# A change to a kernel

A Trainium2 kernel in raw Bass. Each change is traced through the code before it is run; then its result is given, and at the end why.

## The inputs

From the reference program:

~~~python
kernel_name = 'mk_decoder_preln_d1_seqx_r8_7954e2'
~~~

The reference program's inputs, by name, type and shape:

~~~text
x: float32 [32, 64, 128]
ctx_1024: float32 [32, 64, 128]
mask_Bx1xS2_bk0: bool [32, 1, 64]
L0_attn_wq: float32 [8, 128, 64]
L0_attn_wk: float32 [8, 128, 64]
L0_attn_wv: float32 [8, 128, 64]
L0_attn_wo: float32 [8, 64, 128]
L0_attn_w_lr: float32 [128, 2]
L0_attn_w_target: float32 [128, 128]
L0_attn_w_gates: float32 [128, 8]
L0_attn_rms_w: float32 [128]
L0_xattn_W_out: float32 [128, 128]
L0_xattn_scale: float32 []
L0_xattn_log_C: float32 []
L0_ffn_ln_gamma: float32 [128]
L0_ffn_ln_beta: float32 [128]
L0_ffn_router_w: float32 [8, 128]
L0_ffn_gate_up_w: float32 [8, 512, 128]
L0_ffn_down_w: float32 [8, 128, 256]
~~~

## The kernel

This version passes the check below. Parts that the changes do not touch are left out, as marked.

~~~python
from contextlib import ExitStack
import concourse.bass as bass
import numpy as np
from concourse import mybir
ALU = mybir.AluOpType
ACT = mybir.ActivationFunctionType
F32 = mybir.dt.float32
BF16 = mybir.dt.bfloat16
I32 = mybir.dt.int32
U8 = mybir.dt.uint8
AX_X = mybir.AxisListType.X
P = 128
BATCH, S, D = 32, 64, 128
TOK = BATCH * S
NT = TOK // P
H, DH = 8, 64
# ... lines 17 to 76 left out
def decoder_layer(nc, x, ctx, ctxT, mask, wq, wk, wv, wo, small, woutT, guT, downT, consts,
# ... lines 78 to 80 left out
    with ExitStack() as stack:
        def sb(name, shape, dt=F32):
            return stack.enter_context(nc.sbuf_tensor(name, shape, dt))
        def sem(name):
            return stack.enter_context(nc.semaphore(name))
# ... lines 86 to 117 left out
        res_all = sb("res_all", [P, NT, D])
        def several(name, shape, dt=F32, n=BUFS):
            t = sb(name, [shape[0], n] + shape[1:], dt)
            return [t[:, k] for k in range(n)]
# ... lines 122 to 127 left out
        t_sb = several("t_sb", [P, D])
        tT_sb = several("tT_sb", [P, P])
        qT_sb = several("qT_sb", [P, NJ, P])
        k_sb = several("k_sb", [P, NJ, P])
        v_sb = several("v_sb", [P, 2, NJ, DH])
        egate = several("egate", [P, H])
        rowmax = several("rowmax", [P, H])
        probs = several("probs", [P, H, S])
        den = several("den", [P, H])
        fac = several("fac", [P, H])
        pT_sb = several("pT_sb", [P, NJ, P])
        oT_sb = several("oT_sb", [P, 2, NJ // 2, P])
        x1_sb = several("x1_sb", [P, D], n=ROWS)
        stat1 = several("stat1", [P, 6])
        mv1 = several("mv1", [P, 2])
        var1 = several("var1", [P, 1])
        rstd1 = several("rstd1", [P, 1])
        xq_sb = several("xq_sb", [P, D])
        qbd = sb("qbd", [P, HG, P])
        vcb = several("vcb", [P, XH, 2, XC])
        etanh = sb("etanh", [P, XH * S])
        ex_sb = several("ex_sb", [P, XH, S])
        rden = several("rden", [P, HH, 2])
        a_sb = several("a_sb", [P, 2, HH, XD])
        aT_sb = several("aT_sb", [P, 2, S])
        norm_w = sb("norm_w", [P, 2, D])
        x2_sb = several("x2_sb", [P, D], n=ROWS)
        stat2 = several("stat2", [P, 6])
        mv2 = several("mv2", [P, 2])
# ... lines 157 to 163 stand in the diff
        nmax = sb("nmax", [P, 4])
        elog = several("elog", [P, 2, E], n=2)
        esum = several("esum", [P, 2], n=2)
        esum1 = sb("esum1", [P, 2])
        einv = sb("einv", [P, 2])
        pr0 = sb("pr0", [P, 2, E])
        pr1 = sb("pr1", [P, 2, E])
        pr2 = sb("pr2", [P, 2, E])
        top = sb("top", [P, 2, TOPK])
# ... lines 173 to 181 left out
        slot_i = several("slot_i", [P, 2 * TOPK], I32, n=2)
# ... lines 183 to 212 left out
        t_turned, tT_ready = sem("t_turned"), sem("tT_ready")
        q_done, k_done, v_done, gate_done = sem("q_done"), sem("k_done"), sem("v_done"), sem("gate_done")
        qT_ready, k_ready, v_ready = sem("qT_ready"), sem("k_ready"), sem("v_ready")
        egate_ready, s_done, max_ready, shifted, probs_ready = (
            sem("egate_ready"), sem("s_done"), sem("max_ready"), sem("shifted"), sem("probs_ready"))
# ... lines 218 to 221 left out
        x1_ready, x1_stat, x1_mean, x1_var, x1_rstd, xq_ready = (
            sem("x1_ready"), sem("x1_stat"), sem("x1_mean"), sem("x1_var"), sem("x1_rstd"),
            sem("xq_ready"))
        xq_turned, qbd_ready, xs_done, tanh_ready, ex_ready, vcb_ready = (
            sem("xq_turned"), sem("qbd_ready"), sem("xs_done"), sem("tanh_ready"), sem("ex_ready"),
            sem("vcb_ready"))
        ca_done, rden_ready, a_ready, a_turned, aT_ready, x2_done = (
            sem("ca_done"), sem("rden_ready"), sem("a_ready"), sem("a_turned"), sem("aT_ready"),
            sem("x2_done"))
# ... lines 231 to 238 stand in the diff
        both_ready, rank_done, place_ready, at_place, slot_sum, slot_ready = (
            sem("both_ready"), sem("rank_done"), sem("place_ready"), sem("at_place"),
            sem("slot_sum"), sem("slot_ready"))
        pay_ready, extras_ready = sem("pay_ready"), sem("extras_ready")
        swap_ready, row_ready = sem("swap_ready"), sem("row_ready")
        turn_step, turns_ready = sem("turn_step"), sem("turns_ready")
        scattered = [sem("scattered0"), sem("scattered1")]
        total_ready = sem("total_ready")
        count_done, table_step, table_done, table_ready = (
# ... lines 248 to 293 left out
        def after(eng, semaphore, tile):
            if isinstance(tile, int) and tile < 0:
                return
            eng.wait_ge(semaphore, tile + 1)
        def picks(t, n):
            return t // 2 * PICK_STEPS + n + 1
        def settle(eng):
            eng.nop(nofuse=True)
# ... lines 302 to 304 left out
        def has(i, lag):
            return 0 <= i - lag < NT
        def pair_at(i, lag):
            return has(i, lag) and (i - lag) % 2 == 0
        def at(t3, i):
            return t3[:, bass.ds(i, 1), :].rearrange("p a b -> p (a b)")
        def last(t):
            return min(t, NT - 1)
# ... lines 313 to 323 left out
        def store_sums(eng, parts):
            o_v = out.rearrange("(t p) d -> p t d", p=P)
            for n in parts:
                lo, hi = PARTS[n]
                eng.wait_ge(sum_step, len(PARTS) + n + 1)
                eng.dma_start(o_v[:, lo:hi, :], res_all[:, lo:hi, :]).then_inc(stored, 16)
        block = stack.enter_context(nc.Block())
        @block.sync
        def _(sp):
# ... lines 333 to 367 left out
            def load_job(j):
# ... lines 369 to 377 left out
                if (j if j < EARLY else j - EARLY) % LOOK == 0:
                    settle(sp)
# ... lines 380 to 385 left out
                x = nc.s_assert_within(
                    x, 0, E - 1, skip_runtime_bounds_check_because="of the starts, those past the "
                    "last expert's region are under twice its size")
# ... lines 389 to 410 left out
            store_sums(sp, (0, 2, 4))
            for k in range(RING):
                sp.wait_ge(y_out[k], 16 * len(range(k, JOBS, RING)))
            sp.wait_ge(stored, 16 * len(PARTS))
        @block.tensor
        def _(pe):
            def mm(o, l, r, start=True, stop=True, **kw):
                return pe.matmul(o, lhsT=l, rhs=r, start=start, stop=stop, **kw)
            def turn_t(t):
# ... lines 420 to 425 stand in the diff
                if t == 0:
                    pe.wait_ge(l_wk, 16)
                after(pe, tT_ready, t)
                after(pe, k_ready, t - 1)
                after(pe, oT_ready, t - 2)
                for j in range(NJ):
                    ins = mm(ko_bank[:, j * P:(j + 1) * P], wk_sb[:, j * P:(j + 1) * P],
                             tT_sb[t % BUFS])
                ins.then_inc(k_done, 1)
# ... lines 435 to 453 left out
                                 wv_sb[:, r * 256:(r + 1) * 256])
                ins.then_inc(v_done, 1)
            def spread_norm():
                pe.wait_ge(l_c, 16)
                pe.wait_ge(l_small, 16)
                for n in range(2):
                    ins = mm(few_bank[:, n * D:(n + 1) * D], vecs[:, n + 1:n + 2].broadcast_to([P, P]),
                             ident)
                ins.then_inc(norm_done, 1)
# ... lines 463 to 469 stand in the diff
                ins.then_inc(gate_done, 1)
            def scores(t):
                if t == 0:
                    pe.wait_ge(bcst_ready, 1)
                after(pe, qT_ready, t)
                after(pe, k_ready, t)
                after(pe, shifted, t - 1)
                after(pe, x1_ready, t - 2)
# ... lines 478 to 492 left out
            def turn_p(t):
# ... lines 494 to 498 left out
                settle(pe)
# ... lines 500 to 503 left out
            def attend(t):
                after(pe, pT_ready, t)
                after(pe, v_ready, t)
                after(pe, k_ready, last(t + 1))
                if not has(t + 1, 0):
                    after(pe, oT_ready, t - 1)
                settle(pe)
# ... lines 511 to 519 left out
            def project_o(t):
# ... lines 521 to 523 left out
                after(pe, shifted, last(t + 1))
# ... lines 525 to 538 left out
            def cross_scores(t):
# ... lines 540 to 542 left out
                after(pe, pT_ready, last(t + 1))
                after(pe, v_ready, last(t + 1))
                after(pe, a_ready, t - 1)
                after(pe, tanh_ready, t - 1)
                after(pe, shifted, last(t + 2))
                after(pe, oT_ready, last(t + 1))
                settle(pe)
# ... lines 550 to 556 left out
                ins.then_inc(xs_done, 1)
            def cross_attend(t):
                after(pe, ex_ready, t)
                after(pe, vcb_ready, t)
                for h in range(XH):
                    ins = mm(quad[(h % 2) * 64:(h % 2) * 64 + 64, 2,
                                  (h // 2) * 2 * XC:(h // 2 + 1) * 2 * XC],
                             ex_sb[t % BUFS][:, h, :],
                             vcb[t % BUFS][:, h].rearrange("p b c -> p (b c)"))
# ... lines 566 to 572 stand in the diff
                             ident).then_inc(a_turned, 1)
            def cross_project(t):
                after(pe, aT_ready, t)
                after(pe, qbd_ready, last(t + 1))
                if not has(t + 1, 0):
                    after(pe, logit_ready, t - 1)
                settle(pe)
                for r in range(2):
                    for b in range(2):
                        rows = slice(b * 64, b * 64 + 64)
                        ins = mm(few_bank[b * S:(b + 1) * S, 0:D], aT_sb[t % BUFS][rows, r, :],
                                 woutT_sb[rows, r, :], start=(r == 0), stop=(r == 1),
                                 skip_group_check=True)
                ins.then_inc(x2_done, 1)
            def turn_xn(t):
                after(pe, xn_ready, t)
                after(pe, tT_ready, last(t + 4))
                if not has(t + 4, 0):
                    after(pe, egate_ready, last(t + 3))
                after(pe, aT_ready, t)
                pe.transpose(tr_ps, xn_sb[t % ROWS], ident).then_inc(xn_turned, 1)
            def route(t):
                after(pe, xnT_ready, t)
# ... lines 596 to 601 left out
                ins.then_inc(logit_done, 1)
            def rank(t):
                if t == 0:
                    pe.wait_ge(zeroed, 5)
                after(pe, both_ready, t + 1)
                after(pe, total_ready, t - 1)
                after(pe, x2_ready, last(t + 2))
                after(pe, logit_ready, t + 1)
                for n in range(2):
                    mm(rank_ps[:, n], before_b, both_b[:, n], stop=False)
                    if n == 1:
                        mm(rank_ps[:, n], ones_b, both_b[:, 0], start=False, stop=False)
                    mm(rank_ps[:, n], ones_b, total_b[:, 0], start=False, stop=False)
                    ins = mm(rank_ps[:, n], ones_b, total_b[:, 1], start=False)
                ins.then_inc(rank_done, 2)
            def keep_warm(n, dst):
                for _ in range(n):
                    mm(dst, warm[:, 0:P], warm[:, :])
# ... lines 620 to 633 stand in the diff
                    project_o(i - 1)
                if i == -1:
                    keep_warm(2, quad[:, 3])
# ... lines 637 to 650 stand in the diff
                    route(i - 3)
                if i == 0:
                    keep_warm(2, quad[:, 2])
                    spread_norm()
                if has(i, 0):
                    turn_p(i)
                if has(i, 2):
                    turn_a(i - 2)
                if has(i, 1):
# ... lines 660 to 681 left out
            def turn_table():
                pe.wait_ge(table_step, TABLE_STEPS + 1)
                after(pe, xnT_ready, NT - 1)
# ... lines 685 to 718 left out
            def down(j):
                if j == 0:
                    pe.wait_ge(l_down, 16)
                    after(pe, a_ready, NT - 1)
                if j == 1:
                    after(pe, tanh_ready, NT - 1)
                after(pe, y_ready, j - 2)
                after(pe, hid_ready, j)
                e = experts.pop(j)
                for f in range(2):
                    ins = mm(y_ps[j % 2], hidT[j % 4][:, f * P:(f + 1) * P],
# ... lines 730 to 736 stand in the diff
            project_o(14)
            turn_xn(12)
            cross_attend(13)
            project_v(15)
            count_early()
            rank(10)
            turn_p(15)
            pe.wait_ge(early_step, 1)
            route(12)
# ... lines 746 to 748 left out
            cross_project(13)
# ... lines 750 to 759 left out
            cross_project(14)
# ... lines 761 to 765 left out
            rank(12)
            turn_a(15)
            route(14)
            cross_project(15)
# ... lines 770 to 782 left out
            rank(14)
# ... lines 784 to 825 left out
        def _(act):
# ... lines 827 to 834 left out
            def turn_t(t):
# ... lines 836 to 838 left out
                nc.scalar.activation(tT_sb[t % BUFS], tr_ps, ACT.Copy,
                                     scale=vecs[:, 0:1]).then_inc(tT_ready, 1)
# ... lines 841 to 846 left out
            def gates(t):
                after(act, gate_done, t)
                nc.scalar.activation(egate[t % BUFS], gate_ps, ACT.Exp,
                                     scale=-1.0).then_inc(egate_ready, 1)
# ... lines 851 to 853 left out
            def softmax(t):
                after(act, shifted, t)
                nc.scalar.activation(probs[t % BUFS], probs[t % BUFS], ACT.Exp,
                                     scale=float(DH ** -0.5)).then_inc(probs_ready, 1)
# ... lines 858 to 863 left out
            def cross_tanh(t):
# ... lines 865 to 868 left out
                nc.scalar.activation(etanh[:, :].rearrange("p (g x) -> p g x", g=4), xs_ps, ACT.Tanh,
                                     scale=xscale[:, 0:1]).then_inc(tanh_ready, 1)
            def cross_exp(t):
                after(act, tanh_ready, t)
                nc.scalar.activation(ex_sb[t % BUFS].rearrange("p h q -> p (h q)"), etanh[:, :],
                                     ACT.Exp, scale=xscale[:, 1:2]).then_inc(ex_ready, 1)
            def turn_a(t):
                after(act, a_turned, t)
                copy(aT_sb[t % BUFS].rearrange("p r q -> p (r q)"), tr_ps).then_inc(aT_ready, 1)
            def turn_xn(t):
                after(act, xn_turned, t)
                nc.scalar.activation(xnT_sb[t % BUFS], tr_ps, ACT.Identity, bias=vecs[:, 2:3],
                                     scale=vecs[:, 1:2]).then_inc(xnT_ready, 1)
            def keep_norm():
# ... lines 883 to 888 stand in the diff
                if t >= 4 and n == 0:
                    act.wait_ge(picked, picks(t - 4, 2))
                nc.scalar.activation(elog[k][:, n], logit[:, t % 4], ACT.Exp, bias=nmax[:, t % 4:t % 4 + 1],
                                     accum_out=esum[k][:, n:n + 1]).then_inc(elog_ready, 1)
            def step(i):
                if has(i, 0):
                    evacuate_k(i)
                if has(i, 4):
                    turn_xn(i - 4)
                if has(i, 0):
                    evacuate_q(i)
                if i == 1:
                    keep_norm()
                if has(i, 1):
                    evacuate_v(i - 1)
                    turn_p(i - 1)
                if has(i, 3):
                    turn_a(i - 3)
                if has(i, 4):
                    router_exp(i - 4)
                if has(i, 0):
                    gates(i)
                if has(i, 1):
                    turn_o(i - 1)
                if has(i, -1):
                    turn_t(i + 1)
                if has(i, 0):
                    softmax(i)
# ... lines 917 to 922 stand in the diff
                nc.scalar.activation(jsilu[j % 4][:, :], gu_ps[j % 3][:, 0:F],
                                     ACT.Silu).then_inc(jsilu_ready, 1)
            def turn_g(j):
                after(act, g_turned, j)
                after(act, gu_done, j - 3)
                copy(gT_sb[j % 3][:, :], gT_ps).then_inc(gT_ready, 1)
            def take_y(j):
                k = j % RING
                after(act, y_done, j)
                act.wait_ge(y_out[k], 16 * (j // RING))
                if j == FULL - 2:
                    after(act, y_ready, j - 1)
                copy(y_sb[k][:, :], y_ps[j % 2]).then_inc(y_ready, 1)
            evacuate_q(15)
            turn_xn(11)
            evacuate_k(15)
            evacuate_v(14)
            router_exp(11)
            turn_a(12)
            turn_p(14)
            turn_o(14)
            softmax(15)
# ... lines 945 to 950 stand in the diff
            turn_a(13)
            turn_o(15)
            cross_tanh(14)
            cross_exp(14)
            turn_xn(13)
# ... lines 956 to 965 stand in the diff
            turn_xn(15)
            router_exp(14)
            router_exp(15)
# ... lines 969 to 975 stand in the diff
            gate(4)
            turn_g(6)
            turn_g(7)
            gate(5)
            gate(6)
            turn_g(8)
            gate(7)
            gate(8)
            turn_g(9)
# ... lines 985 to 1005 left out
        def _(dve):
            def aggregate(mv, st, st_ready, mv_ready, t):
                after(dve, st_ready, t)
                settle(dve)
                nc.vector.bn_aggr(mv, st).then_inc(mv_ready, 1)
            def x_statistics(first, stop):
# ... lines 1012 to 1018 left out
                nc.vector.tensor_scalar(var_a[:, first:stop], mv_a[:, first:stop, 1], 1.0 + RMS_EPS,
                                        RMS_EPS * LN_EPS, ALU.mult, ALU.add).then_inc(a_var, 1)
            def normalize(t):
                dve.wait_ge(a_rstd, group_of(t, XSTATS) + 1)
                after(dve, t_turned, t - BUFS)
                nc.vector.tensor_scalar(t_sb[t % BUFS], x_all[:, t], mv_a[:, t, 0:1], rstd_a[:, t:t + 1],
                                        ALU.subtract, ALU.mult).then_inc(t_ready, 1)
# ... lines 1026 to 1029 left out
            def shift(t):
                after(dve, max_ready, t)
                nc.vector.tensor_tensor(
                    probs[t % BUFS].rearrange("p (j a) k -> p a j k", a=2), s_ps,
                    rowmax[t % BUFS].rearrange("p (a j) -> p a j", a=2).unsqueeze(3).broadcast_to(
                        [P, 2, NJ, S]), ALU.subtract).then_inc(shifted, 1)
            def sum_probs(t):
                after(dve, probs_ready, t)
                nc.vector.tensor_reduce(den[t % BUFS], probs[t % BUFS], AX_X, ALU.add).then_inc(den_ready, 1)
            def factor(t):
                after(dve, den_ready, t)
                after(dve, egate_ready, t)
                nc.vector.scalar_tensor_tensor(out=den[t % BUFS], in0=egate[t % BUFS], scalar=1.0, in1=den[t % BUFS],
                                               op0=ALU.add, op1=ALU.mult).then_inc(fac_sum, 1)
# ... lines 1044 to 1046 left out
            def weigh(t):
                after(dve, fac_ready, t)
                nc.vector.tensor_tensor(probs[t % BUFS], probs[t % BUFS], fac[t % BUFS].unsqueeze(2).broadcast_to([P, H, S]),
                                        ALU.mult).then_inc(weighed, 1)
            def residual1(t):
                after(dve, wo_done, t)
                nc.vector.tensor_tensor(x1_sb[t % ROWS], sw_bank[:, 0:D], x_all[:, t],
                                        ALU.add).then_inc(x1_ready, 1)
            def take_x1_stats(t):
                after(dve, x1_ready, t)
                nc.vector.bn_stats(stat1[t % BUFS], x1_sb[t % ROWS]).then_inc(x1_stat, 1)
            def take_x1_mean(t):
                aggregate(mv1[t % BUFS], stat1[t % BUFS], x1_stat, x1_mean, t)
            def x1_variance(t):
                after(dve, x1_mean, t)
                nc.vector.tensor_scalar(var1[t % BUFS], mv1[t % BUFS][:, 1:2], LN_EPS, None,
                                        ALU.add).then_inc(x1_var, 1)
            def cross_query(t):
                after(dve, x1_rstd, t)
                nc.vector.tensor_scalar(xq_sb[t % BUFS], x1_sb[t % ROWS], mv1[t % BUFS][:, 0:1], rstd1[t % BUFS][:, 0:1],
                                        ALU.subtract, ALU.mult).then_inc(xq_ready, 1)
            def spread_query(t):
                after(dve, xq_turned, t)
                after(dve, xs_done, t - 1)
                nc.vector.tensor_tensor(
                    qbd[:, :, :], few_bank[:, 0:P].unsqueeze(1).broadcast_to([P, HG, P]),
                    cst[:, C_HEAD:C_HEAD + HG].unsqueeze(2).broadcast_to([P, HG, P]),
                    ALU.mult).then_inc(qbd_ready, 1)
# ... lines 1075 to 1077 left out
            def cross_weigh(t):
                after(dve, rden_ready, t)
                for b in range(2):
                    ins = nc.vector.tensor_tensor(
                        a_sb[t % BUFS][:, b], ca_ps[:, :, b, 0:XD],
                        rden[t % BUFS][:, :, b:b + 1].broadcast_to([P, HH, XD]), ALU.mult)
                ins.then_inc(a_ready, 1)
            def residual2(t):
                after(dve, x2_done, t)
                after(dve, res_ready, t - ROWS)
                nc.vector.tensor_tensor(x2_sb[t % ROWS], few_bank[:, 0:D], x1_sb[t % ROWS], ALU.add).then_inc(x2_ready, 1)
            def take_x2_stats(t):
# ... lines 1090 to 1095 stand in the diff
                nc.vector.tensor_scalar(var2[t % BUFS][:, 0:1], mv2[t % BUFS][:, 1:2], LN_EPS, None, ALU.add)
                nc.vector.tensor_scalar(var2[t % BUFS][:, 1:2], mv2[t % BUFS][:, 1:2], 1.0 + LN_EPS,
                                        LN_EPS * LN_EPS, ALU.mult, ALU.add).then_inc(x2_var, 1)
            def norm_x(t):
                after(dve, x2_rstd, t)
# ... lines 1101 to 1109 stand in the diff
                                        ALU.min).then_inc(logit_ready, 1)
            def max_logit(t):
                after(dve, logit_ready, t)
                nc.vector.tensor_reduce(nmax[:, t % 4:t % 4 + 1], logit[:, t % 4], AX_X, ALU.max,
                                        negate=True).then_inc(nmax_ready, 1)
            rev2 = rev.unsqueeze(1).broadcast_to([P, 2, E])
            def choose(t, n):
                if n == 0:
                    after(dve, elog_ready, t + 1)
                    ins = nc.vector.tensor_scalar(esum1[:, :], esum[t // 2 % 2], ROUTER_EPS, None, ALU.add)
# ... lines 1120 to 1129 left out
                elif n == 2:
                    ins = nc.vector.tensor_tensor(
                        pr0[:, :, :], elog[t // 2 % 2],
                        einv[:, :].unsqueeze(2).broadcast_to([P, 2, E]), ALU.mult)
# ... lines 1134 to 1136 left out
                elif n == 9:
                    ins = nc.vector.scalar_tensor_tensor(
                        out=pr2[:, :, :], in0=onehot[:, :, 0], scalar=-4.0, in1=pr1[:, :, :],
                        op0=ALU.mult, op1=ALU.add)
                elif n > 0:
# ... lines 1142 to 1149 left out
                    elif m == 2:
                        ins = nc.vector.tensor_tensor(first[:, k], largest[:, k], rev2, ALU.mult)
# ... lines 1152 to 1158 left out
            def chosen(t):
# ... lines 1160 to 1162 left out
                nc.vector.tensor_tensor(both_b[:, :, :], onehot[:, :, 0], onehot[:, :, 1],
                                        ALU.add).then_inc(both_ready, 2)
# ... lines 1165 to 1174 left out
            def row_number(t):
# ... lines 1176 to 1181 left out
                for c in range(TOPK):
                    ins = nc.vector.scalar_tensor_tensor(
                        out=row_f[:, :, c], in0=swap[:, :], scalar=float(TOK * (1 - 2 * c)),
                        in1=rows_sb[:, t:t + 2, c], op0=ALU.mult, op1=ALU.add)
                ins.then_inc(row_ready, 2)
            def add_total(t):
# ... lines 1188 to 1191 left out
                nc.vector.tensor_tensor(total_b[:, :, :], total_b[:, :, :], both_b[:, :, :],
                                        ALU.add).then_inc(total_ready, 2)
            def place_rows(t, n):
                if n == 0:
                    after(dve, rank_done, t + 1)
                    nc.vector.tensor_tensor(
                        place[:, :, :], rank_ps,
                        cst[:, C_BASE:C_BASE + E].unsqueeze(1).broadcast_to([P, 2, E]),
                        ALU.add).then_inc(place_ready, 2)
                elif n == 1:
                    after(dve, place_ready, t + 1)
                    for k in range(TOPK):
                        ins = nc.vector.tensor_tensor(scratch[:, :, k], onehot[:, :, k],
                                                      place[:, :, :], ALU.mult)
                    ins.then_inc(at_place, 2)
                elif n == 2:
                    after(dve, at_place, t + 1)
                    nc.vector.tensor_reduce(slot_f[:, :, :], scratch[:, :, :, :], AX_X,
                                            ALU.add).then_inc(slot_sum, 2)
# ... lines 1211 to 1218 left out
            def prepare(i):
                if i == XSTEPS[0]:
                    x_statistics(*XSTATS[0])
                if i == 0:
# ... lines 1223 to 1225 left out
                    nc.vector.tensor_scalar(xscale[:, 0:1], scal[:, 0:1], float(1 / np.sqrt(XD)),
                                            None, ALU.mult).then_inc(xscale_ready, 1)
                if i == 1:
                    dve.wait_ge(l_c, 16)
                    dve.wait_ge(l_mask, 16)
                    nc.vector.tensor_scalar(valid[:, :], mask_sb[:, :], -1.0, 1.0, ALU.mult,
                                            ALU.add).then_inc(valid_ready, 1)
                    dve.wait_ge(valid_ready, 1)
                    nc.vector.tensor_tensor(
                        side_ok[:, :, :], valid[:, :].unsqueeze(2).broadcast_to([P, NT, 2]),
                        cst[:, C_SIDE:C_SIDE + 2].unsqueeze(1).broadcast_to([P, NT, 2]),
                        ALU.mult).then_inc(valid_ready, 1)
            def step(i):
                prepare(i)
                if pair_at(i, 6):
# ... lines 1241 to 1243 left out
                if pair_at(i, 6):
# ... lines 1245 to 1247 left out
                if pair_at(i, 7):
                    place_rows(i - 7, 2)
                if pair_at(i, 6):
# ... lines 1251 to 1253 left out
                if pair_at(i, 6):
# ... lines 1255 to 1257 left out
                if pair_at(i, 6):
                    choose(i - 6, 9)
                if pair_at(i, 7):
# ... lines 1261 to 1263 left out
                if pair_at(i, 6):
                    choose(i - 6, 10)
                if pair_at(i, 7):
# ... lines 1267 to 1269 left out
                if pair_at(i, 6):
# ... lines 1271 to 1273 left out
                if pair_at(i, 6):
# ... lines 1275 to 1277 left out
                if pair_at(i, 6):
# ... lines 1279 to 1281 left out
                if pair_at(i, 6):
# ... lines 1283 to 1285 left out
                if pair_at(i, 6):
# ... lines 1287 to 1296 left out
                if pair_at(i, 6):
                    place_rows(i - 6, 0)
                if has(i, 3):
                    cross_weigh(i - 3)
                if has(i, 4):
                    clip_logits(i - 4)
                if pair_at(i, 6):
                    row_extras(i - 6)
                    place_rows(i - 6, 1)
                if has(i, -1):
                    normalize(i + 1)
                if i == XSTEPS[1]:
# ... lines 1309 to 1315 stand in the diff
                    row_max(i)
                if pair_at(i, 5):
                    choose(i - 5, 0)
                if has(i, 0):
                    shift(i)
                if pair_at(i, 5):
                    choose(i - 5, 1)
                    choose(i - 5, 2)
                if has(i, 3):
                    residual2(i - 3)
                if pair_at(i, 5):
# ... lines 1327 to 1330 left out
                if pair_at(i, 5):
# ... lines 1332 to 1336 left out
            def early_table(n):
                if n == 0:
                    after(dve, rank_done, EARLY_TILES + 1)
                    ins = nc.vector.tensor_scalar(counts[:, :], early_count_ps, float(-P), None, ALU.add)
# ... lines 1341 to 1346 left out
                elif n == 2:
                    ins = nc.vector.tensor_reduce(tiles[:, :], over[:, :, :], AX_X, ALU.add)
                elif n == 3:
                    ins = nc.vector.tensor_tensor(
                        cumw[:, :, :], tri, tiles[:, :].unsqueeze(1).broadcast_to([P, E, E]), ALU.mult)
                elif n == 4:
                    ins = nc.vector.tensor_reduce(cum[:, :], cumw[:, :, :], AX_X, ALU.add)
                elif n == 5:
                    ins = nc.vector.tensor_scalar(past[:, :], cum[:, :], lane, None, ALU.is_le)
                elif n == 6:
                    ins = nc.vector.tensor_tensor(skip[:, :], past[:, :], tiles[:, :], ALU.mult)
                elif n == 7:
                    ins = nc.vector.tensor_reduce(jsum[:, 0:1], past[:, :], AX_X, ALU.add)
                elif n == 8:
                    ins = nc.vector.tensor_reduce(jsum[:, 1:2], skip[:, :], AX_X, ALU.add)
                elif n == 9:
                    ins = nc.vector.tensor_scalar(jval[:, 2:3], jsum[:, 1:2], lane, float(-P),
                                                  ALU.subtract, ALU.mult)
                elif n == 10:
                    ins = nc.vector.tensor_scalar(jval[:, 1:2], jsum[:, 0:1], float(E - 1), None, ALU.min)
                elif n == 11:
                    ins = nc.vector.scalar_tensor_tensor(out=jval[:, 0:1], in0=jsum[:, 0:1],
                                                         scalar=float(CAP), in1=jval[:, 2:3],
                                                         op0=ALU.mult, op1=ALU.add)
                ins.then_inc(early_step, 1)
            def copy_early_table():
# ... lines 1373 to 1378 left out
                nc.vector.tensor_tensor(taken_next[:, :], taken[:, 1:E + 1], taken[:, 0:E],
                                        ALU.subtract).then_inc(early_step, 1)
                nc.vector.tensor_tensor(lane_first[:, :], taken[:, 0:1], lane,
                                        ALU.add).then_inc(early_step, 1)
            def final_table(n):
# ... lines 1384 to 1392 left out
                elif n == 2:
                    ins = nc.vector.tensor_reduce(tiles[:, :], over[:, :, :], AX_X, ALU.add)
                elif n == 3:
                    nc.vector.tensor_tensor(
                        cumw[:, :, :], tri, tiles[:, :].unsqueeze(1).broadcast_to([P, E, E]),
                        ALU.mult).then_inc(table_step, 1)
                    dve.wait_ge(early_step, TABLE_STEPS + 3)
                    ins = nc.vector.tensor_tensor(left[:, :], tiles[:, :], taken_next[:, :], ALU.subtract)
                elif n == 4:
                    ins = nc.vector.tensor_reduce(cum[:, :], cumw[:, :, :], AX_X, ALU.add)
                elif n == 5:
                    ins = nc.vector.scalar_tensor_tensor(out=past[:, :], in0=cum[:, :], scalar=lane,
                                                         in1=taken[:, 0:E], op0=ALU.subtract,
                                                         op1=ALU.is_le)
                elif n == 6:
                    ins = nc.vector.tensor_tensor(skip[:, :], past[:, :], left[:, :], ALU.mult)
                elif n == 7:
                    ins = nc.vector.tensor_reduce(jsum[:, 0:1], past[:, :], AX_X, ALU.add)
                elif n == 8:
                    ins = nc.vector.tensor_reduce(jsum[:, 1:2], skip[:, :], AX_X, ALU.add)
                elif n == 9:
                    ins = nc.vector.tensor_scalar(jval[:, 2:3], jsum[:, 1:2], lane_first[:, :], float(-P),
                                                  ALU.subtract, ALU.mult)
                elif n == 10:
                    ins = nc.vector.tensor_scalar(jval[:, 1:2], jsum[:, 0:1], float(E - 1), None, ALU.min)
                elif n == 11:
                    ins = nc.vector.scalar_tensor_tensor(out=jval[:, 0:1], in0=jsum[:, 0:1],
                                                         scalar=float(CAP), in1=jval[:, 2:3],
                                                         op0=ALU.mult, op1=ALU.add)
# ... lines 1422 to 1425 left out
            def count_turns(n):
                if n > 0:
                    dve.wait_ge(turn_step, n)
                if n == 0:
                    ins = nc.vector.tensor_tensor(upto[:, :], cum[0:1, E - 2:E], taken[0:1, E - 2:E],
                                                  ALU.subtract)
                elif n == 1:
                    ins = nc.vector.scalar_tensor_tensor(
# ... lines 1434 to 1436 left out
                        op0=ALU.mult, op1=ALU.add)
                elif n == 2:
                    ins = nc.vector.tensor_scalar(turns_up[:, :, :], turns_f[:, :, :], WHOLE, None, ALU.add)
                elif n == 3:
                    ins = nc.vector.tensor_scalar(turns_f[:, :, :], turns_up[:, :, :], WHOLE, 16.0,
                                                  ALU.subtract, ALU.mult)
# ... lines 1443 to 1445 left out
            def gate(j):
                after(dve, jsilu_ready, j)
                after(dve, y_done, j - 4)
                nc.vector.tensor_tensor(hidT[j % 4][:, :], jsilu[j % 4][:, :], gu_ps[j % 3][:, F:2 * F],
                                        ALU.mult).then_inc(hid_ready, 1)
            def weigh_rows(j):
# ... lines 1452 to 1455 left out
                nc.vector.scalar_tensor_tensor(
                    out=xp_sb[j % 2][:, :], in0=g_sb[k][:, 0:D], scalar=g_sb[k][:, D:D + 1],
                    in1=norm_w[:, 0], op0=ALU.mult, op1=ALU.mult).then_inc(xp_ready, 1)
# ... lines 1459 to 1463 left out
                nc.vector.scalar_tensor_tensor(
                    out=xw_sb[j % 3][:, :], in0=norm_w[:, 1], scalar=g_sb[k][:, D:D + 1],
                    in1=xp_sb[j % 2][:, :], op0=ALU.mult, op1=ALU.add).then_inc(rows_ready, 1)
# ... lines 1467 to 1475 left out
            sum_probs(14)
            residual1(13)
            take_x1_stats(13)
            take_x1_mean(13)
            x1_variance(13)
            norm_x(11)
            factor(14)
            invert(14)
            cross_query(13)
# ... lines 1485 to 1491 stand in the diff
            spread_query(13)
            choose(10, 1)
            row_max(15)
            shift(15)
            choose(10, 2)
            choose(10, 3)
            residual2(12)
            choose(10, 4)
# ... lines 1500 to 1575 left out
            take_x2_stats(14)
            choose(12, 9)
            take_x2_mean(14)
            choose(12, 10)
            x2_variance(14)
            choose(12, 11)
            copy_early_table()
            choose(12, 12)
            choose(12, 13)
# ... lines 1585 to 1604 stand in the diff
            weigh_rows(4)
            clip_logits(15)
            max_logit(15)
            choose(14, 0)
            choose(14, 1)
            choose(14, 2)
            choose(14, 3)
            place_rows(12, 1)
            row_number(12)
# ... lines 1614 to 1618 left out
            choose(14, 4)
            choose(14, 5)
            weigh_rows(6)
            choose(14, 6)
            choose(14, 7)
            choose(14, 8)
            choose(14, 9)
            gate(1)
            choose(14, 10)
# ... lines 1628 to 1634 stand in the diff
            chosen(14)
            row_number(14)
            take_y(0)
            gate(3)
            place_rows(14, 0)
            add_total(14)
            place_rows(14, 1)
            place_rows(14, 2)
            place_rows(14, 3)
# ... lines 1644 to 1697 left out
            dve.wait_ge(res_ready, NT)
            for c in range(TOPK):
                for n, (lo, hi) in enumerate(PARTS):
# ... lines 1701 to 1703 left out
                    r = res_all[:, lo:hi, :]
                    nc.vector.tensor_tensor(r, r, y_all[:, c, lo:hi, :],
                                            ALU.add).then_inc(sum_step, 1)
        @block.gpsimd
        def _(pool):
# ... lines 1709 to 1715 left out
            def values(t):
# ... lines 1717 to 1722 left out
                nc.gpsimd.tensor_tensor(
                    vc[:, :, :, 0:XD],
                    ctx_all[:, t].rearrange("p (h d) -> p h d", h=XH).unsqueeze(2).broadcast_to([P, XH, 2, XD]),
                    ok.unsqueeze(1).unsqueeze(3).broadcast_to([P, XH, 2, XD]), ALU.mult)
                ins = nc.gpsimd.tensor_copy(vc[:, :, :, XD], ok.unsqueeze(1).broadcast_to([P, XH, 2]))
                ins.then_inc(vcb_ready, 1)
            def x1_power(t):
                after(pool, x1_var, t)
                power(rstd1[t % BUFS], var1[t % BUFS], x1_rstd)
# ... lines 1732 to 1742 stand in the diff
                if t >= 4:
                    pool.wait_ge(scattered[k], 64 * (t // 4))
                for n in range(2):
                    nc.gpsimd.tensor_copy(
                        pay[k][:, n, :, 0:D],
                        xn_sb[(t + n) % ROWS].unsqueeze(1).broadcast_to([P, TOPK, D])).then_inc(pay_ready, 1)
            def scatter(t, c):
                k = t // 2 % 2
                if t == 0:
# ... lines 1752 to 1760 left out
                if i == -1:
                    pool.wait_ge(l_c, 16)
                for n, (lo, hi) in enumerate(XSTATS):
                    if i == XSTEPS[n] + (1 if n > 1 else 0):
                        after(pool, a_var, n)
                        power(rstd_a[:, lo:hi], var_a[:, lo:hi], a_rstd)
            def step(i):
                x_power(i)
                if has(i, 0):
# ... lines 1770 to 1781 stand in the diff
                    scatter(i - 8, 3)
                if pair_at(i, 7):
                    scatter(i - 7, 2)
                if pair_at(i, 5):
                    fill_rows(i - 5)
            tile_steps(step)
            def send(j):
                k = j % RING
                after(pool, rows_ready, j)
                after(pool, y_ready, j)
                settle(pool)
                nc.gpsimd.indirect_dma_start(
                    results, bass.IndirectOffsetOnAxis(meta[j % (2 * RING)][:, 0:1].bitcast(I32), 0),
# ... lines 1795 to 1820 stand in the diff
            scatter(12, 3)
            scatter(12, 0)
            scatter(12, 2)
            fill_rows(14)
            send(0)
            scatter(14, 0)
            scatter(14, 1)
            scatter(14, 3)
            scatter(14, 2)
            send(1)
            send(2)
            send(3)
            send(4)
            send(5)
            send(6)
            send(7)
            send(8)
            send(9)
# ... lines 1839 to 1845 stand in the diff
ROWS = 4
XGROUPS = ((0, 2), (2, 6), (6, 11), (11, NT))
XSTATS = ((0, 2), (2, 6), (6, 8), (8, 10), (10, 12), (12, 14), (14, NT))
XSTEPS = (-1, 0, 2, 4, 6, 8, 10)
PICK_STEPS = 15
TABLE_STEPS = 12
RING = 6
LOOK = 3
FULL = 15
# ... lines 1855 to 1895 left out
~~~

## The check

Each version is built for the chip and then run in the instruction-level simulator with its race detector on. The run must end, and the outputs must be finite and agree with the reference within bounds. A version can fail by a data race, a semaphore race, a deadlock, NaN or inf, wrong values, a read of memory that it has not written, or a refusal by the build. The simulator fills memory that was never written with NaN and refuses most reads of bytes that still belong to an earlier tile.

## Change 1, to the kernel above

~~~diff
--- before.py
+++ after.py
@@ -157,7 +157,7 @@
         var2 = several("var2", [P, 2])
         rstd2 = several("rstd2", [P, 2])
         xn_sb = several("xn_sb", [P, D], n=ROWS)
-        xhat = several("xhat", [P, D], n=ROWS)
+        line2 = several("line2", [P, 2], n=ROWS)
         pay = several("pay", [P, 2, TOPK, ROW], n=2)
         xnT_sb = several("xnT_sb", [P, P])
         logit = sb("logit", [P, 4, E])
@@ -231,8 +231,8 @@
         x2_ready, x2_stat, x2_mean, x2_var, x2_rstd = (
             sem("x2_ready"), sem("x2_stat"), sem("x2_mean"), sem("x2_var"), sem("x2_rstd"))
         norm_done, norm_ready = sem("norm_done"), sem("norm_ready")
-        res_ready, xhat_ready, xn_ready, xn_turned, xnT_ready, logit_done = (
-            sem("res_ready"), sem("xhat_ready"), sem("xn_ready"), sem("xn_turned"),
+        res_ready, line2_ready, xn_ready, xn_turned, xnT_ready, logit_done = (
+            sem("res_ready"), sem("line2_ready"), sem("xn_ready"), sem("xn_turned"),
             sem("xnT_ready"), sem("logit_done"))
         logit_ready, nmax_ready, elog_ready = sem("logit_ready"), sem("nmax_ready"), sem("elog_ready")
         picked = sem("picked")
@@ -420,6 +420,7 @@
                 if t == 0:
                     pe.wait_ge(l_c, 16)
                 after(pe, t_ready, t)
+                after(pe, aT_ready, t - 4)
                 after(pe, egate_ready, t - 1)
                 pe.transpose(tr_ps, t_sb[t % BUFS], ident).then_inc(t_turned, 1)
             def project_k(t):
@@ -463,7 +464,8 @@
             def gates(t):
                 if t == 0:
                     pe.wait_ge(l_small, 16)
-                after(pe, aT_ready, t - 3)
+                after(pe, tT_ready, t)
+                after(pe, xnT_ready, t - 4)
                 for b in range(2):
                     rows = slice(b * S, (b + 1) * S)
                     ins = mm(gate_ps[rows], tT_sb[t % BUFS][:, rows], wgate_sb[:, :])
@@ -566,7 +568,7 @@
                 ins.then_inc(ca_done, 1)
             def turn_a(t):
                 after(pe, a_ready, t)
-                after(pe, tT_ready, last(t + 3))
+                after(pe, egate_ready, last(t + 3))
                 after(pe, xnT_ready, t - 1)
                 settle(pe)
                 pe.transpose(tr_ps, a_sb[t % BUFS].rearrange("p b h d -> p (b h d)"),
@@ -620,14 +622,12 @@
             pe.wait_ge(warm_ready, 1)
             keep_warm(11, quad[:, 3])
             def step(i):
-                if has(i, 0) and i > 0:
-                    gates(i)
                 if has(i, 1):
                     attend(i - 1)
+                if has(i, 3):
+                    cross_project(i - 3)
                 if has(i, -1):
                     turn_t(i + 1)
-                if has(i, 3):
-                    cross_project(i - 3)
                 if has(i, 2):
                     cross_scores(i - 2)
                 if has(i, 1):
@@ -637,14 +637,14 @@
                 if has(i, -1):
                     project_k(i + 1)
                     project_q(i + 1)
-                if i == -1:
-                    gates(0)
+                if pair_at(i, 5):
+                    rank(i - 5)
                 if has(i, 3):
                     turn_xn(i - 3)
                 if has(i, 2):
                     cross_attend(i - 2)
-                if pair_at(i, 5):
-                    rank(i - 5)
+                if has(i, -1):
+                    gates(i + 1)
                 if has(i, 0):
                     project_v(i)
                 if has(i, 3):
@@ -730,7 +730,6 @@
                              downT_sb[:, bass.ds(e, 1), f, :].rearrange("p a d -> p (a d)"),
                              start=(f == 0), stop=(f == 1))
                 ins.then_inc(y_done, 1)
-            gates(15)
             attend(14)
             cross_project(12)
             cross_scores(13)
@@ -883,6 +882,11 @@
                 act.wait_ge(norm_done, 1)
                 copy(norm_w[:, :, :].rearrange("p n d -> p (n d)"),
                      few_bank[:, 0:2 * D]).then_inc(norm_ready, 1)
+            def carry(t):
+                after(act, line2_ready, t)
+                nc.scalar.activation(res_all[:, t], x2_sb[t % ROWS], ACT.Identity,
+                                     bias=line2[t % ROWS][:, 1:2],
+                                     scale=line2[t % ROWS][:, 0:1]).then_inc(res_ready, 1)
             def router_exp(t):
                 after(act, nmax_ready, t)
                 k, n = t // 2 % 2, t % 2
@@ -917,6 +921,8 @@
                 if has(i, 2):
                     cross_tanh(i - 2)
                     cross_exp(i - 2)
+                if has(i, 4):
+                    carry(i - 4)
             tile_steps(step)
             def gate(j):
                 after(act, gu_done, j)
@@ -945,6 +951,7 @@
             gates(15)
             cross_tanh(13)
             cross_exp(13)
+            carry(11)
             turn_xn(12)
             evacuate_v(15)
             turn_p(15)
@@ -956,10 +963,12 @@
             router_exp(12)
             router_exp(13)
             turn_a(14)
+            carry(12)
             cross_tanh(15)
             cross_exp(15)
             turn_xn(14)
             turn_a(15)
+            carry(13)
             turn_g(0)
             turn_g(1)
             turn_g(2)
@@ -969,7 +978,9 @@
             gate(0)
             gate(1)
             gate(2)
+            carry(14)
             turn_g(3)
+            carry(15)
             turn_g(4)
             gate(3)
             turn_g(5)
@@ -1090,6 +1101,7 @@
                 after(dve, x2_ready, t)
                 nc.vector.bn_stats(stat2[t % BUFS], x2_sb[t % ROWS]).then_inc(x2_stat, 1)
             def take_x2_mean(t):
+                after(dve, line2_ready, t - BUFS)
                 aggregate(mv2[t % BUFS], stat2[t % BUFS], x2_stat, x2_mean, t)
             def x2_variance(t):
                 after(dve, x2_mean, t)
@@ -1101,9 +1113,6 @@
                 after(dve, pay_ready, t - ROWS)
                 nc.vector.tensor_scalar(xn_sb[t % ROWS], x2_sb[t % ROWS], mv2[t % BUFS][:, 0:1], rstd2[t % BUFS][:, 1:2],
                                         ALU.subtract, ALU.mult).then_inc(xn_ready, 1)
-            def norm_xhat(t):
-                nc.vector.tensor_scalar(xhat[t % ROWS], x2_sb[t % ROWS], mv2[t % BUFS][:, 0:1], rstd2[t % BUFS][:, 0:1],
-                                        ALU.subtract, ALU.mult).then_inc(xhat_ready, 1)
             def clip_logits(t):
                 after(dve, logit_done, t)
                 nc.vector.tensor_scalar(logit[:, t % 4], logit_ps, -CLAMP, CLAMP, ALU.max,
@@ -1309,7 +1318,6 @@
                     x_statistics(*XSTATS[1])
                 if has(i, 4):
                     max_logit(i - 4)
-                    norm_xhat(i - 4)
                 if has(i, 2):
                     spread_query(i - 2)
                 if has(i, 0):
@@ -1485,7 +1493,6 @@
             weigh(14)
             cross_invert(12)
             cross_weigh(12)
-            norm_xhat(11)
             clip_logits(11)
             max_logit(11)
             choose(10, 0)
@@ -1585,20 +1592,17 @@
             choose(12, 14)
             norm_x(14)
             chosen(12)
-            norm_xhat(12)
             cross_invert(15)
             cross_weigh(15)
             place_rows(12, 0)
             weigh_rows(0)
             clip_logits(14)
-            norm_xhat(13)
             weigh_rows(1)
             residual2(15)
             take_x2_stats(15)
             take_x2_mean(15)
             x2_variance(15)
             weigh_rows(2)
-            norm_xhat(14)
             norm_x(15)
             max_logit(14)
             weigh_rows(3)
@@ -1628,7 +1632,6 @@
             choose(14, 11)
             choose(14, 12)
             gate(2)
-            norm_xhat(15)
             choose(14, 13)
             choose(14, 14)
             add_total(12)
@@ -1732,11 +1735,12 @@
             def x2_power(t):
                 after(pool, x2_var, t)
                 power(rstd2[t % BUFS], var2[t % BUFS], x2_rstd)
-            def carry(t):
-                after(pool, xhat_ready, t)
-                settle(pool)
-                nc.gpsimd.tensor_tensor(res_all[:, t], x2_sb[t % ROWS], xhat[t % ROWS],
-                                        ALU.add).then_inc(res_ready, 1)
+            def line(t):
+                after(pool, x2_rstd, t)
+                after(pool, res_ready, t - ROWS)
+                nc.gpsimd.tensor_scalar(line2[t % ROWS][:, 0:1], rstd2[t % BUFS][:, 0:1], 1.0, None, ALU.add)
+                nc.gpsimd.tensor_scalar(line2[t % ROWS][:, 1:2], mv2[t % BUFS][:, 0:1], rstd2[t % BUFS][:, 0:1],
+                                        -1.0, ALU.mult, ALU.mult).then_inc(line2_ready, 1)
             def fill_rows(t):
                 k = t // 2 % 2
                 after(pool, xn_ready, t + 1)
@@ -1770,12 +1774,11 @@
                     values(i)
                 if has(i, 3):
                     x2_power(i - 3)
+                    line(i - 3)
                 if pair_at(i, 7):
                     scatter(i - 7, 0)
                 if has(i, 1):
                     x1_power(i - 1)
-                if has(i, 6):
-                    carry(i - 6)
                 if pair_at(i, 7):
                     scatter(i - 7, 1)
                 if pair_at(i, 8):
@@ -1795,26 +1798,24 @@
                     y_sb[k][:, :], None, bounds_check=TOPK * TOK - 1,
                     oob_is_err=False).then_inc(y_out[k], 16)
             x2_power(12)
-            carry(9)
+            line(12)
             values(15)
-            carry(10)
             x1_power(14)
             scatter(8, 3)
             scatter(8, 1)
             x2_power(13)
+            line(13)
             scatter(8, 2)
             x1_power(15)
             scatter(8, 0)
             fill_rows(10)
-            carry(11)
             scatter(10, 1)
             x2_power(14)
+            line(14)
             scatter(10, 2)
-            carry(12)
-            carry(13)
             x2_power(15)
+            line(15)
             scatter(10, 3)
-            carry(14)
             scatter(10, 0)
             fill_rows(12)
             scatter(12, 1)
@@ -1839,7 +1840,6 @@
             send(10)
             send(11)
             send(12)
-            carry(15)
             for i in range(FULL, JOBS + 2):
                 send(i - 2)
 BUFS = 3
~~~

### Trace

1. The hunks in order.
- SBUF: `xhat` [P,4,D] becomes `line2` [P,4,2]; semaphore `xhat_ready` becomes `line2_ready`.
- PE `turn_t`: adds `aT_ready, t - 4`.
- PE `gates`: `aT_ready, t - 3` replaced by `tT_ready, t` and `xnT_ready, t - 4`.
- PE `turn_a`: `tT_ready, last(t+3)` replaced by `egate_ready, last(t+3)`.
- PE `step`: `gates(i+1)` moves behind `cross_attend`; `cross_project(i-3)` moves before `turn_t(i+1)`; `rank(i-5)` moves before `turn_xn(i-3)`; the tail's `gates(15)` goes.
- ACT: new `carry` writes `res_all`, reads `x2_sb`, `line2`, increments `res_ready`; placed last in `step` and in the tail for 11..15.
- DVE: `take_x2_mean` waits `line2_ready, t - BUFS`; `norm_xhat` and its calls go.
- Pool: `carry` replaced by `line`, after each `x2_power`.

2. Arithmetic. Old: x2 + (x2 − mean)·rstd. New: x2·(1 + rstd) + (mean·rstd·−1), with the same column `rstd2[:, 0:1]`. They are equal up to rounding. `ACT.Identity` takes [P,1] fp32 SBUF scale and bias. The Trainium skill, "ScalarE activation tables: per-element evaluation and per-set limits", allows both as per-partition pointers. `line` touches only SBUF, which is legal for GpSimd. SBUF use shrinks.

3. Counts. The tails begin with PE `attend(14)` and ACT `evacuate_q(15)`, so the last `step` is i = 14. The loop gives `line(0..11)` plus tail 12..15, `carry(0..10)` plus tail 11..15 in rising order, and `gates(0..15)` from i = −1..14. Each semaphore reaches 16, so `dve.wait_ge(res_ready, NT)` can be met.

4. `line2`, `mv2`, `rstd2`, `x2_sb`.
- `line(t)` reads `rstd2` behind `x2_rstd, t`. It reads `mv2` through x2_mean → x2_var → x2_rstd.
- Slot t%4 is rewritten behind `res_ready, t - ROWS`.
- `mv2[t%3]` is rewritten behind the new `line2_ready, t - BUFS`.
- `rstd2[t%3]` is rewritten behind x2_var(t), which follows that same wait.
- `x2_sb[t%4]` is rewritten behind `residual2`'s `res_ready, t - ROWS`, now incremented by its reader `carry`.
- Column 0 is written by an instruction with no increment, followed by the one that increments. Both use the same partitions, so the same Q7 core. The Trainium skill, "TensorE: Matmul & The Clock Gate", calls GpSimd strict FIFO per Q7 core, so column 0 is covered.

5. Do the new waits close a cycle in the loop? ACT `carry(i-4)` needs Pool `line(i-4)` of step i−1. That `line` needs `carry(i-8)` of step i−4. DVE `residual2(i-3)` needs `carry(i-7)` of step i−3. All point backwards. In the tail, ACT `carry(12)` needs `x2_power(12)`, the first Pool tail line, and `carry(13)` needs `residual2(13)` ← `carry(9)`. `residual2(15)` needs `carry(11)`, which sits early in ACT's tail.

6. The bank of `tr_ps` and `gate_ps`. The old `turn_t` waits on `egate_ready` and the old `gates` on `aT_ready`, so the two share a bank. The Trainium skill, "PSUM — Partial Sum Buffer", says two engines in one bank and quadrant collide even at different columns. The new PE order of writes in step i is `turn_t(i+1)`, `turn_xn(i-3)`, `gates(i+1)`, `turn_a(i-2)`. PE may have further users of that bank in lines left out.
- `turn_t(t)`: `aT_ready, t-4` covers `turn_a(i-3)`, the last write of the previous step; `egate_ready, t-1` covers gates(i). Checked at t=5: needs aT≥2, egate≥5.
- `turn_xn(i-3)` waits `tT_ready, last(t+4)` = i+1, the write just before it.
- `gates(i+1)` waits `xnT_ready, t-4` = i−3 and `tT_ready, i+1`.
- `turn_a(i-2)` waits `egate_ready, last(t+3)` = i+1.
The bank is ordered at each hand-over, provided each wait can be met.

7. Can `turn_a`'s new wait be met? The ACT order in step i is evacuate_k(i), `turn_xn(i-4)`, evacuate_q(i), evacuate_v(i−1), turn_p(i−1), `turn_a(i-3)`, router_exp, `gates(i)`, turn_o(i−1), `turn_t(i+1)`, softmax(i). The diff does not move `gates(i)` in this list.
Take PE step 2. `turn_a(0)` waits `egate_ready` for tile `last(3)` = 3, so a value ≥ 4. That increment comes from ACT `gates(3)` in ACT step 3. In ACT step 3, `has(3, 3)` holds, so `turn_a(0)` is issued before `gates(3)`, and it opens with `after(act, a_turned, t)`: a_turned ≥ 1. The only increment of `a_turned` is on PE's transpose in `turn_a`: `ident).then_inc(a_turned, 1)`.

8. Is there a way out of that? The ACT queue is in program order, so the wait on `a_turned` blocks `gates(3)` behind it. Before that point ACT has run `gates(0)`, `gates(1)` and `gates(2)` in steps 0 to 2, leaving `egate_ready` = 3. PE needs 4 before it transposes `a_sb[0]`. ACT needs that transpose before it raises `egate_ready` to 4. The cycle is closed on printed lines and holds on every schedule. The removed wait had no such cycle: `tT_ready, last(0+3)` came from ACT `turn_t(3)` in ACT step 2, ahead of ACT `turn_a(0)`.

9. Does something fail before step 2 ends?
- Step −1: PE `gates(0)` waits tT≥1, from ACT `turn_t(0)` in ACT step −1.
- Step 0: PE `turn_t(1)` waits egate≥1, from ACT `gates(0)`, which needs gate_done≥1 from step −1. This is met.
- `egate[t%3]`: ACT `gates(t)` stays in ACT step t, behind softmax(t−1). Only three tiles, slots 0, 1 and 2, are written before the stop.
- `cross_project` and `rank` first run at i=3 and i=5 (`pair_at(5,5)`), after PE stalls.
- `line(0)` is in Pool step 3 and waits on `x2_power(0)`, which needs `cross_project(0)`, so neither it nor `carry(0)` runs.
- `gates(i+1)` writes the bank after ACT has read `turn_t(i+1)`; `turn_t(i+2)` waits for egate(i+1). No unordered access appears in steps −1..2.

10. The remaining reorderings, briefly. `rank(i-5)` waits `x2_ready, last(t+2)` = i−3 from DVE `residual2(i-3)`, which needs `cross_project(i-3)`, still earlier in the step. `cross_project(i-3)` waits `aT_ready, i-3`, which sits behind the cycle of step 8. In the tail, ACT `turn_a(12)` also precedes `gates(15)`, while PE `turn_a(12)` waits egate for tile 15, the same cycle again.

11. Weighing. The new `line`/`carry` path is ordered and numerically equal, and no earlier race was found. The cycle PE `turn_a(0)` → `egate_ready` ≥ 4 → ACT `gates(3)` → behind ACT `turn_a(0)` → `a_turned` ≥ 1 → PE `turn_a(0)` is certain. The forecast is a hang at PE step 2 and ACT step 3, with `egate_ready` at 3 and `a_turned` at 0.

Verdict before the run: it deadlocks (chance of passing: 2 in 100).

### Result

The version deadlocked.

~~~text
DeadlockException: Deadlock detected!
simulate(): machine quiescent with 29 timeline(s) still parked — deadlock:
  core 0 I-1330: parked on SemWait { wait: SyncWait { sync_type: semaphore, id: 136, ant_name: Some("egate_ready"), wait_mode: sem_ge_imm, wait_value: Some(4), wait_reg: None }, receive_overhead_ns: 12 }
  core 0 I-4690: parked on SemWait { wait: SyncWait { sync_type: semaphore, id: 165, ant_name: Some("a_turned"), wait_mode: sem_ge_imm, wait_value: Some(1), wait_reg: None }, receive_overhead_ns: 8 }
  core 0 I-5553: parked on SemWait { wait: SyncWait { sync_type: semaphore, id: 156, ant_name: Some("xq_turned"), wait_mode: sem_ge_imm, wait_value: Some(2), wait_reg: None }, receive_overhead_ns: 11 }
[cut]
~~~

## Trying a fix

Steps 7 and 8 found this cycle, and step 10 its tail copy: I-1330 waits for `egate_ready` 4, I-4690 for `a_turned` 1. The message is cut afterwards. ACT's order must match PE's new order, so `gates` goes before `turn_a` in loop and tail, keeping every bank wait.

~~~diff
--- before.py
+++ after.py
@@ -907,10 +907,10 @@
                     evacuate_v(i - 1)
                     turn_p(i - 1)
+                if has(i, 0):
+                    gates(i)
                 if has(i, 3):
                     turn_a(i - 3)
                 if has(i, 4):
                     router_exp(i - 4)
-                if has(i, 0):
-                    gates(i)
                 if has(i, 1):
                     turn_o(i - 1)
@@ -944,4 +944,5 @@
             evacuate_k(15)
             evacuate_v(14)
+            gates(15)
             router_exp(11)
             turn_a(12)
@@ -949,5 +950,4 @@
             turn_o(14)
             softmax(15)
-            gates(15)
             cross_tanh(13)
             cross_exp(13)
~~~

ACT now raises `egate_ready` to 4 before it waits for `a_turned` 1, and its reads follow PE's writes: `turn_t`, `turn_xn`, `gates`, `turn_a`. `gates(i)` still follows `softmax(i - 1)`, so `egate` slots likely stay safe. Counts stay at 16. The risk is a second cycle from the earlier `rank`, whose `both_ready` comes from left-out DVE lines, or a bank shared in left-out lines. Both look less likely than a pass. Chance of passing: 82 in 100.

The patched version passed the check.

The pass confirms that the cycle is gone from loop and tail together; neither move was tested alone, and the patched version was not run on a chip. It cures the fault and keeps all of the change. ACT's `turn_a` and `router_exp` now stand behind the wait on `gate_done`; for `turn_a`, PE's new wait on `egate_ready` asks for that order anyway. The forecast puts `both_ready` in left-out lines, but `chosen` prints "`ALU.add).then_inc(both_ready, 2)`"; left out are the lines before that increment, its loop call and its call for tile 10.

## Why change 1 failed

The rule comes from the code: an engine's `wait_ge` holds everything written after it, so an increment placed behind that wait cannot feed it. The order `turn_a` before `gates` stood in the passing kernel too; there PE waited on `tT_ready, last(t + 3)`, raised by ACT's `turn_t` one step earlier. On a chip (not run) the failing version would hang too: each of the two waits needs an increment that stands behind the other, whatever the timing.

The trace in hindsight. Steps 7 and 8 decided it, and they hold. The second cycle, of step 10, was never reached in the failing run; the patched version removes it by moving `gates(15)` forward. Step 6 inferred the shared bank of `tr_ps` and `gate_ps` from the waits, since the allocation is left out, and step 9 could not see the omitted PE lines. The patched version keeps `line` and `carry`, and its pass bears out in the simulator what steps 2 to 5 say of them.

To carry over. When a change points a wait at a different semaphore or a later tile index in a hand-synchronised kernel, find the producing call in the other engine's program order and check that no wait before it needs the waiting instruction, directly or through other engines. Do this for the loop body and again for the hand-written tail.
